# A change to a kernel

A Trainium2 kernel in raw Bass. Each change is traced through the code before it is run; then its result is given, and at the end why.

## The inputs

From the reference program:

~~~python
kernel_name = 'mk_conv_preact_d4_conv_nchw128_r4_c3ca42'
~~~

The reference program's inputs, by name, type and shape:

~~~text
x: float32 [4, 32, 16, 16]
L0_conv_w1: float32 [8, 32]
L0_conv_b1: float32 [8]
L0_conv_bn_gamma: float32 [8]
L0_conv_bn_beta: float32 [8]
L0_conv_bn_mean: float32 [8]
L0_conv_bn_var: float32 [8]
L0_conv_w2: float32 [49, 8]
L0_conv_b2: float32 [49]
L1_conv_conv1_w: float32 [32, 32, 3, 3]
L1_conv_conv1_b: float32 [32]
L1_conv_bn1_g: float32 [32]
L1_conv_bn1_b: float32 [32]
L1_conv_bn1_m: float32 [32]
L1_conv_bn1_v: float32 [32]
L1_conv_off_w: float32 [18, 32, 3, 3]
L1_conv_off_b: float32 [18]
L1_conv_dconv_w: float32 [32, 32, 3, 3]
L1_conv_dconv_b: float32 [32]
L1_conv_bn2_g: float32 [32]
L1_conv_bn2_b: float32 [32]
L1_conv_bn2_m: float32 [32]
L1_conv_bn2_v: float32 [32]
L2_conv_w_d: float32 [5, 32, 32, 1, 9]
L2_conv_w_u: float32 [5, 32, 32, 1, 9]
L2_conv_w_r: float32 [5, 32, 32, 9, 1]
L2_conv_w_l: float32 [5, 32, 32, 9, 1]
L3_conv_gn_weight: float32 [32]
L3_conv_gn_bias: float32 [32]
L3_conv_w1: float32 [64, 32]
L3_conv_b1: float32 [64]
L3_conv_w2: float32 [32, 64]
L3_conv_b2: float32 [32]
~~~

## The kernel

This version passes the check below. Parts that the changes do not touch are left out, as marked.

~~~python
from contextlib import ExitStack
import concourse.bass as bass
from concourse import mybir
F32 = mybir.dt.float32
BF16 = mybir.dt.bfloat16
ALU = mybir.AluOpType
ACT = mybir.ActivationFunctionType
AX = mybir.AxisListType
B, C, H, W = 4, 32, 16, 16
P = B * C
HW = H * W
Q = 32
RANK = 8
K7 = 7
FILTERS = RANK + 1
HALO7 = 8 + K7 - 1
ROWS7 = 11
UNITS7 = 5
HID_BANKS = (1, 2, 0, 1)
TAPS = 9
PAD = H + 2
OFFS = 2 * TAPS * B
NB = 3
STEPS = 20
LANE = 4 * H
DOTS = 4
ROUND = 12582912.0
KNN = 9
LINE = 128
LINES = 2
G = LINES * B
PARTS3 = 3 * KNN * B
SPAN = LINE * LINES
KB = KNN * B
TRIO = 3 * B
VAR, GAMMA, BIAS, MEAN, BETA = (NB * i for i in range(5))
W1R = 5 * NB
GN_W, GN_B, FFN_B2, FFN_B1, EPS, OFF_B = (W1R + RANK * B + i for i in range(6))
NPAR = OFF_B + OFFS
C_AVG, C_PAIR, C_NORM, C_DOTS = 0, P, 2 * P, 2 * P + B
C_BASE = C_DOTS + DOTS * DOTS * B
C_IOTA = C_BASE + 2 * OFFS
NCST = C_IOTA + 16
CB_EYE, CB_NEG, CB_COUNT, CB_TAP, CB_ONE = 0, LINE, 2 * LINE, 2 * LINE + KNN * B, 2 * LINE + KNN * (B + G)
NCB = CB_ONE + LINE
W_OFF, W_DEF = 0, TAPS * OFFS
NW1 = W_DEF + TAPS * P
WARM = (9, 23, 12, 14, 5, 1, 1)
IMAGE_SHARE = {"vector": (0, 7), "scalar": (7, 11), "gpsimd": (11, 12)}
HAT_GROUPS = ((0, 1), (1, 2), (2, 4), (4, 7), (7, 9))
OWN_GROUPS = 1
PAIRED_TAPS = 2
POOL_UNITS = {(6, 1)}
VECTOR_DRAINS = {27, 33, 35}
HAT_AT = {4: 2, 8: 3, 16: 4}
EARLY_STEPS = 4
BORDERS = 2
NT_ROWS = 2 * Q + B
SHIFTS = (1, PAD - 1, PAD, PAD + 1)
NEAR, FAR = 4, 4
SPREAD_BANKS = (2, 5, 2)
ROW_BANKS = (1, 0)
HALVES = (slice(0, P), slice(P, HW))
TURN_BANK = (0, 4)
IMAGE_BANK = 4
Z_BANKS = ((6, 7), (0, 1))
H_BANKS, Y_BANKS = ((5, 6), (7, 1)), (2, 3)
def pieces(step):
    r = H // 2 ** (5 - step % 5)
    if step // 5 % 2:
        r = (H - r) % H
    return [(r, 0, H - r)] + ([(0, H - r, r)] if r else [])
def updates(steps):
    return sum(len(pieces(n)) for n in range(steps))
def build(nc, x_d, par_d, ident_d, taps_d, wconv_d, wa_d, wb_d, wc_d, cst_d, sel_d, sel0_d, cb_d, out_d):
    with ExitStack() as ctx:
        def sb(name, shape, dt=F32):
            return ctx.enter_context(nc.sbuf_tensor(name, shape, dt))
        def sem(name):
            return ctx.enter_context(nc.semaphore(name))
        def view(ap, *dims):
            return bass.AP(ap.tensor, ap.offset, [list(ap.ap[0])] + [list(d) for d in dims])
        ps = ctx.enter_context(nc.psum_tensor("ps", [P, 8, 512], F32))
        par = sb("par", [P, NPAR])
        ident = sb("ident", [P, P])
# ... lines 86 to 101 left out
        x0 = sb("x0", [P, HW])
        x1 = sb("x1", [P, HW])
        x2 = sb("x2", [P, HW])
        x3 = sb("x3", [P, HW])
# ... lines 106 to 110 left out
        g0t = sb("g0t", [P, 2, P])
        f0 = sb("f0", [Q, HW])
        fr0 = sb("fr0", [Q, 2, HW])
        fparts = sb("fparts", [3 * Q, HW], BF16)
        hid = sb("hid", [P, RANK, HW])
        prod3 = sb("prod3", [P, 2 * UNITS7, HW])
        prod0 = prod3[:, :, :].rearrange("p (u r) n -> p u r n", r=2)
        part0 = sb("part0", [P, 8, HW])
        g1x = sb("g1x", [3 * C, B, PAD * W])
        g1 = sb("g1", [P, HW])
        a1x = sb("a1x", [P, 3, PAD * W])
        base = sb("base", [P, 2, OFFS])
        base0 = sb("base0", [P, 2, 2 * B, 16])
        pos = sb("pos", [P, 2, OFFS])
        hats = sb("hats", [P, 2, TAPS, 2 * B, 16])
        mixed = sb("mixed", [P, 2, TAPS * P])
        st = sb("st", [P, 2, 2, B, HW])
        s = sb("s", [P, 2, 2, B, HW])
        r1 = sb("r1", [P, HW])
        g2 = sb("g2", [P, HW])
        yt = sb("yt", [P, B, LANE])
        ytb = sb("ytb", [P, B, LANE])
        g3p = sb("g3p", [P, PAD * PAD])
        maps = sb("maps", [P, 1 + DOTS, PAD * PAD])
        g3c = sb("g3c", [P, HW])
        norm3 = sb("norm3", [P, 3 * Q])
        norms0 = sb("norms0", [3 * Q, PAD * W])
        dots0 = sb("dots0", [P, 2, HW])
        lapw = sb("lapw", [P, 2 * W + LINE])
# ... lines 140 to 170 left out
        v_step, a_step, g_step = sem("v_step"), sem("a_step"), sem("g_step")
        bn_std, zeros_ready = sem("bn_std"), sem("zeros_ready")
        bn_ready, borders_zeroed = sem("bn_ready"), sem("borders_zeroed")
        var_ready, std_ready = sem("var_ready"), sem("std_ready")
        g0_ready, g0_turned, g0t_ready = sem("g0_ready"), sem("g0_turned"), sem("g0t_ready")
        f_done, f_ready, fparts_ready = sem("f_done"), sem("f_ready"), sem("fparts_ready")
        hid_done, hid_ready, filt_done = sem("hid_done"), sem("hid_ready"), sem("filt_done")
        prod0_ready, fold0_ready, sum0_ready = sem("prod0_ready"), sem("fold0_ready"), sem("sum0_ready")
        g1_ready, g1_laid = sem("g1_ready"), sem("g1_laid")
        conv_done, a1_ready = sem("conv_done"), sem("a1_ready")
        a1_left, a1_right, off_done = sem("a1_left"), sem("a1_right"), sem("off_done")
        base_ready = sem("base_ready")
        mixed_done, mixed_ready = sem("mixed_done"), sem("mixed_ready")
        pos_ready, own_hats_ready, dist_ready = sem("pos_ready"), sem("own_hats_ready"), sem("dist_ready")
        early_doubled = sem("early_doubled")
        absd_ready, hats_ready = sem("absd_ready"), sem("hats_ready")
        prod_v, prod_g = sem("prod_v"), sem("prod_g")
        turned, drained_a, drained_v = sem("turned"), sem("drained_a"), sem("drained_v")
        sampled, r1_ready = sem("sampled"), sem("r1_ready")
        g2_ready = sem("g2_ready")
        y_laid = (sem("pair0_laid"), sem("pair1_laid"))
        z_done, band_doubled = sem("z_done"), sem("band_doubled")
        pair_updated = (sem("pair0_updated"), sem("pair1_updated"))
        rows_turned, image_turned = sem("rows_turned"), sem("image_turned")
        sel_zeroed, sel_loaded, sel_ready = sem("sel_zeroed"), sem("sel_loaded"), sem("sel_ready")
        fills_ready, lapw_ready = sem("fills_ready"), sem("lapw_ready")
        g3_ready, g3p_ready, sq_ready, map_v = sem("g3_ready"), sem("g3p_ready"), sem("sq_ready"), sem("map_v")
        g3c_ready, avg_done, avx_ready, lap_done = sem("g3c_ready"), sem("avg_done"), sem("avx_ready"), sem("lap_done")
        norms_done, norms0_ready, norms_turned = sem("norms_done"), sem("norms0_ready"), sem("norms_turned")
        dots_done, dots0_ready, dots_turned = sem("dots_done"), sem("dots0_ready"), sem("dots_turned")
# ... lines 201 to 213 left out
        def group_of(k):
            return next(c for c, (k0, k1) in enumerate(HAT_GROUPS) if k0 <= k < k1)
        def hat_group(c):
            k0, k1 = HAT_GROUPS[c]
            return view(hats[:, 0, k0, 0, 0:1], (TAPS * 8 * 16, 2), (16, 8 * (k1 - k0)), (1, 16))
        def distances(c):
            k0, k1 = HAT_GROUPS[c]
            return (view(pos[:, 0, 8 * k0:8 * k0 + 1], (OFFS, 2), (1, 8 * (k1 - k0)), (0, 16)),
                    view(cst[:, C_IOTA:C_IOTA + 1], (0, 2), (0, 8 * (k1 - k0)), (1, 16)))
        def flat_group(c):
            k0, k1 = HAT_GROUPS[c]
            return view(hats[:, 0, k0, 0, 0:1], (TAPS * 8 * 16, 2), (1, 128 * (k1 - k0)))
        def turn_of(e):
            k, n = e // 4, e % 4
            return (k, n % 2, n // 2) if k < PAIRED_TAPS else (k, n // 2, n % 2)
        def turn_bank(e):
            return 1 + (e + 4) % 6
        def inner(padded):
            return padded[:, 1:1 + H, 1:1 + W]
        def rows(flat):
            return flat.rearrange("p (h w) -> p h w", w=W)
        g3v = g3p[:, :].rearrange("p (h w) -> p h w", w=PAD)
        def to_columns(b, j):
            return (view(g2[Q * b:Q * b + Q, j:j + 1], (4, 4), (W, H)),
                    view(yt[Q * j:Q * j + Q, b, 0:1], (H, 4), (1, H)))
        def to_taps(b, dx):
            frm, to = max(dx - 1, 0), max(1 - dx, 0)
            n = W - abs(dx - 1)
            return (rows(g1[Q * b:Q * b + Q, :])[:, :, frm:frm + n],
                    rows(g1x[C * dx:C * dx + C, b, W:W + HW])[:, :, to:to + n])
        def images(engine):
            share = IMAGE_SHARE[engine]
            return [(n // 3, n % 3) for n in range(*share)]
        def moves(pair, engine):
            share = {"vector": (0, 4), "scalar": (4, 7), "gpsimd": (7, 8)}[engine]
            return [(2 * pair + n // 4, n % 4) for n in range(*share)]
        block = ctx.enter_context(nc.Block())
        @block.sync
        def _(sp):
            sp.dma_start(x0[:, :], x_d).then_inc(x_loaded, 16)
            sp.dma_start(par[:, :], par_d).then_inc(par_loaded, 16)
            sp.dma_start(ident[:, :], ident_d).then_inc(ident_loaded, 16)
            sp.dma_start(taps7[:, 0:4, :, :], taps_d[:, 0:4, :, :]).then_inc(taps_loaded, 16)
            sp.dma_start(sel0[:, :], sel0_d).then_inc(sel0_loaded, 16)
            sp.dma_start(taps7[:, 4:FILTERS, :, :], taps_d[:, 4:FILTERS, :, :]).then_inc(late_taps_loaded, 16)
            sp.dma_start(cst[:, :], cst_d).then_inc(cst_loaded, 16)
            sp.dma_start(wconv[:, :], wconv_d).then_inc(wa_loaded, 16)
            sp.dma_start(wa[:, 0:W_DEF], wa_d[:, 0:W_DEF]).then_inc(wa_loaded, 16)
            sp.dma_start(wa[:, W_DEF:NW1], wa_d[:, W_DEF:NW1]).then_inc(wa_loaded, 16)
            for a in range(4):
                sp.dma_start(wband[Q * a:Q * a + Q, :, a:a + TAPS, :], wb_d).then_inc(band_loaded, 16)
            sp.dma_start(wc[:, :], wc_d).then_inc(wc_loaded, 16)
            sp.dma_start(cb[:, :], cb_d).then_inc(wc_loaded, 16)
            sp.wait_ge(sel_zeroed, 1)
            for r in range(4):
                sp.dma_start(sel16[Q * r:Q * r + TRIO, :], sel_d[0:TRIO, 0:3 * P]).then_inc(sel_loaded, 16)
            for n, pixels in enumerate(HALVES):
                sp.wait_ge(y_ready, n + 1)
                sp.dma_start(out_d[:, pixels], y[:, pixels]).then_inc(stored, 16)
            sp.wait_ge(stored, 32)
        @block.gpsimd
        def _(g):
            own = [0]
            def step(ins):
                own[0] += 1
                ins.then_inc(g_step, 1)
                g.wait_ge(g_step, own[0])
            g.memset(a1x[:, :, :], 0.0).then_inc(borders_zeroed, 1)
            g.wait_ge(prod0_ready, 1)
            step(g.tensor_tensor(part0[:, 1, :], part0[:, 0, :], prod0[:, 0, 0, :], ALU.add))
            g.wait_ge(prod0_ready, 2)
            step(g.tensor_tensor(part0[:, 2, :], part0[:, 1, :], prod0[:, 1, 0, :], ALU.add))
            step(g.tensor_tensor(part0[:, 3, :], part0[:, 2, :], prod0[:, 1, 1, :], ALU.add))
            g.wait_ge(fold0_ready, 1)
            g.tensor_tensor(part0[:, 5, :], part0[:, 3, :], part0[:, 4, :], ALU.add).then_inc(sum0_ready, 1)
            g.wait_ge(borders_zeroed, BORDERS)
            g.wait_ge(g1_ready, 1)
            for b, dx in images("gpsimd"):
                src, dst = to_taps(b, dx)
                g.tensor_copy(dst, src).then_inc(g1_laid, 1)
            g.wait_ge(g1_laid, 3 * B)
            g.wait_ge(cst_loaded, 16)
            g.wait_ge(par_loaded, 16)
            step(g.tensor_tensor(base[:, :, :], cst[:, C_BASE:C_BASE + 2 * OFFS].rearrange("p (a b) -> p a b", a=2),
                                 view(par[:, OFF_B:OFF_B + 1], (0, 2), (1, OFFS)), ALU.add))
            g.tensor_tensor(base0[:, :, :, :], view(base[:, 0, 0:1], (OFFS, 2), (1, 2 * B), (0, 16)),
                            view(cst[:, C_IOTA:C_IOTA + 1], (0, 2), (0, 2 * B), (1, 16)),
                            ALU.subtract).then_inc(base_ready, 1)
            g.wait_ge(base_ready, 1)
            for a in (1, 2):
# ... lines 304 to 307 left out
            def multiply(k, half):
                g.wait_ge(hats_ready, group_of(k) - OWN_GROUPS + 1)
                g.wait_ge(turned, 4 * (k - 1))
                g.tensor_tensor(
                    st[:, k % 2, half, :, :].rearrange("p b (y x) -> p b y x", x=W),
                    view(hats[:, half, k, 0, 0:1], (16, B), (1, H), (0, W)),
                    view(hats[:, half, k, B, 0:1], (16, B), (0, H), (1, W)), ALU.mult).then_inc(prod_g, 1)
# ... lines 315 to 325 left out
            step(g.memset(norm3[:, :], 0.0))
            for dx in range(3):
                g.tensor_copy(norm3[:, Q * dx:Q * dx + B], cst[:, C_NORM:C_NORM + B]).then_inc(fills_ready, 1)
            step(g.memset(lapw[:, :], 0.0))
            g.wait_ge(ident_loaded, 16)
            g.wait_ge(fills_ready, 6)
            step(g.tensor_scalar(neg[:, :], ident[0:B, 0:B], -1.0, None, ALU.mult))
            step(g.tensor_scalar(lapw[:, W:W + LINE], ident[:, :], 4.0 / C, None, ALU.mult))
            step(g.tensor_scalar(lapn[:, :], ident[:, :], -1.0 / C, None, ALU.mult))
            for to in (0, 2 * W):
                band = lapw[:, to:to + LINE]
                step(g.tensor_tensor(band, band, lapn[:, :], ALU.add))
            for n, (to, frm) in enumerate(((W + 1, 0), (W, 1))):
                band = view(lapw[:, to:to + 1], (W, 8), (1, W - 1))
                g.tensor_tensor(band, band, view(lapn[:, frm:frm + 1], (W, 8), (1, W - 1)),
                                ALU.add).then_inc(lapw_ready, 1)
                g.wait_ge(lapw_ready, n + 1)
            g.wait_ge(g2_ready, 1)
            for pair in range(2):
                for b, j in moves(pair, "gpsimd"):
                    src, dst = to_columns(b, j)
                    g.tensor_copy(dst, src).then_inc(y_laid[pair], 1)
            g.wait_ge(mm_ready, 4)
            step(g.tensor_scalar(df[:, 1, :], df[:, 0, :], mm[:, 1:2], mm[:, 3:4], ALU.subtract, ALU.mult))
            step(g.tensor_scalar(df[:, 2, :], df[:, 1, :], 7.0, ROUND, ALU.mult, ALU.add))
            g.tensor_scalar(kn[:, :], df[:, 2, :], ROUND - 1.0, float(KNN), ALU.subtract, ALU.min).then_inc(kn_ready, 1)
            g.wait_ge(gn_ready, 1)
            g.wait_ge(kn_ready, 1)
            g.tensor_scalar(rows(gnout[:, :]), g3v[:, 1:1 + H, 1:1 + W], gn[:, 3:4], par[:, GN_B:GN_B + 1],
                            ALU.mult, ALU.add).then_inc(gnout_ready, 1)
            g.wait_ge(gnout_ready, 1)
# ... lines 357 to 368 left out
        def _(a):
            def norm_std(n):
                a.wait_ge(var_ready, n + 1)
                a.activation(std[:, n:n + 1], mv[:, n, 1:2], ACT.Sqrt,
                             bias=par[:, EPS:EPS + 1]).then_inc(std_ready, 1)
# ... lines 374 to 379 left out
            def zero_edge(edge):
                a.activation(edge.rearrange("p n t c -> p n (t c)"), view(zeros[0:Q, 0:1], (0, STEPS), (1, 3 * C)),
                             ACT.Copy).then_inc(band_zeroed, 1)
            zero_edge(wband[0:Q, :, TAPS:12, :])
            a.wait_ge(bn_ready, 1)
# ... lines 385 to 387 left out
            a.activation(fparts[0:Q, :], ps[0:Q, 0, 0:HW], ACT.Relu, bias=bnshift[0:Q, 0:1],
                         scale=bnscale[0:Q, 0:1]).then_inc(f_ready, 1)
            for i in range(4):
                a.wait_ge(hid_done, i + 1)
                a.activation(hid[:, 2 * i:2 * i + 2, :].rearrange("p r n -> p (r n)"), ps[:, HID_BANKS[i], :],
                             ACT.Copy).then_inc(hid_ready, 1)
            zero_edge(wband[3 * Q:P, :, 0:3, :])
            norm_std(1)
            a.wait_ge(borders_zeroed, BORDERS)
            a.wait_ge(g1_ready, 1)
            for b, dx in images("scalar"):
                src, dst = to_taps(b, dx)
                a.activation(dst, src, ACT.Copy).then_inc(g1_laid, 1)
            a.wait_ge(conv_done, 1)
            a.activation(a1x[:, 1, W:W + HW], ps[:, 0, 0:HW], ACT.Relu, bias=bnshift[:, 1:2],
                         scale=bnscale[:, 1:2]).then_inc(a1_ready, 1)
            a.wait_ge(a1_ready, 1)
            a.activation(rows(a1x[:, 2, W:W + HW])[:, :, 0:W - 1], rows(a1x[:, 1, W:W + HW])[:, :, 1:W],
                         ACT.Copy).then_inc(a1_left, 1)
            def hat(c):
                a.wait_ge(dist_ready, c + 1)
                a.activation(flat_group(c), flat_group(c), ACT.Abs).then_inc(absd_ready, 1)
                a.wait_ge(absd_ready, c - OWN_GROUPS + 1)
                a.activation(flat_group(c), flat_group(c), ACT.Relu, scale=-1.0, bias=1.0).then_inc(hats_ready, 1)
            for b in range(B):
# ... lines 413 to 415 left out
                a.activation(view(mixed[:, 0, TAPS * C * b:TAPS * C * b + 1], (TAPS * P, 2), (1, 8 * C)),
                             ps[:, 1 + b, :].rearrange("p (a b) -> p a b", a=2), ACT.Copy).then_inc(mixed_ready, 1)
            for e in range(4 * TAPS):
                if e == 2:
                    a.wait_ge(mixed_done, B + 1)
                    a.activation(view(mixed[:, 0, 8 * C:8 * C + 1], (TAPS * P, 2), (TAPS * C, B), (1, C)),
                                 ps[:, 0, 0:2 * P].rearrange("p (a b c) -> p a b c", a=2, b=B),
                                 ACT.Copy).then_inc(mixed_ready, 1)
                if e in HAT_AT:
                    hat(HAT_AT[e])
# ... lines 426 to 428 left out
                a.wait_ge(turned, e + 1)
                if k >= 2:
                    a.wait_ge(sampled, 2 * (k - 2) + kb + 1)
                a.activation(s[:, k % 2, kb, 2 * pair:2 * pair + 2, :], ps[:, turn_bank(e), :],
                             ACT.Copy).then_inc(drained_a, 1)
            a.wait_ge(sampled, 2 * TAPS)
            a.activation(r1[:, :], ps[:, 0, 0:HW], ACT.Relu, bias=bnshift[:, 2:3],
                         scale=bnscale[:, 2:3]).then_inc(r1_ready, 1)
            norm_std(2)
            a.wait_ge(g2_ready, 1)
            for pair in range(2):
                for b, j in moves(pair, "scalar"):
                    src, dst = to_columns(b, j)
                    a.activation(dst, src, ACT.Copy).then_inc(y_laid[pair], 1)
            a.wait_ge(band_zeroed, 6)
            a.wait_ge(band_loaded, 64)
            for n in range(EARLY_STEPS, STEPS):
                a.mul(wband[:, n, :, :], wband[:, n, :, :], 2.0).then_inc(band_doubled, 1)
            a.wait_ge(sel_loaded, 64)
            a.activation(sel[:, :], sel16[:, :], ACT.Copy).then_inc(sel_ready, 1)
            norm_std(3)
            a.wait_ge(g3_ready, 1)
            a.activation(rows(g3c[:, :]), g3v[:, 1:1 + H, 1:1 + W], ACT.Copy).then_inc(g3c_ready, 1)
            a.wait_ge(g3p_ready, 3)
            a.activation(maps[:, 0, :], g3p[:, :], ACT.Square).then_inc(sq_ready, 1)
            a.wait_ge(avg_done, 1)
            a.activation(avx[:, :], ps[:, 6, 0:LINES * B], ACT.Copy).then_inc(avx_ready, 1)
            a.wait_ge(norms_done, 1)
            for dx in range(3):
                group = slice(Q * dx, Q * dx + B)
                a.activation(norms0[group, :].rearrange("p (h w) -> p h w", w=W),
                             view(ps[group, 7, dx:dx + 1], (PAD, PAD), (1, W)), ACT.Copy).then_inc(norms0_ready, 1)
            a.wait_ge(dots_done, 1)
            a.activation(dots0[:, :, :].rearrange("p s n -> p (s n)"), ps[:, 1, :], ACT.Copy).then_inc(dots0_ready, 1)
            a.wait_ge(norms_turned, 1)
            a.activation(nn[:, :, :, :].rearrange("p l (y x) b -> p (l y) x b", x=3),
# ... lines 465 to 469 left out
            a.wait_ge(wf_turned, 1)
            a.activation(wrows[:, 0:LINE], ps[:, ROW_BANKS[0], 0:LINE], ACT.Copy).then_inc(wrows_ready, 1)
            a.wait_ge(rden_turned, 1)
            a.activation(rrows[:, :], ps[0:B, 1, HW:2 * HW], ACT.Copy).then_inc(rrows_ready, 1)
            a.wait_ge(r_spread, 1)
            a.activation(rb[:, :], ps[:, 1, 0:HW], ACT.Copy).then_inc(rb_ready, 1)
            for n, pixels in enumerate(HALVES):
                a.wait_ge(h_done, n + 1)
# ... lines 478 to 480 left out
        def _(v):
            own = [0]
            def step(ins):
                own[0] += 1
                ins.then_inc(v_step, 1)
                v.wait_ge(v_step, own[0])
            def stats(n, image):
                step(v.bn_stats(st6[:, n, :], image))
                v.bn_aggr(mv[:, n, :], st6[:, n, :]).then_inc(var_ready, 1)
            def rstd_of(n):
                v.wait_ge(std_ready, n + 1)
                step(v.reciprocal(rstd[:, n:n + 1], std[:, n:n + 1]))
            def normed(n, out, image, signal):
                v.wait_ge(var_ready, n + 1)
                rstd_of(n)
                v.tensor_scalar(out, image, mv[:, n, 0:1], rstd[:, n:n + 1], ALU.subtract,
                                ALU.mult).then_inc(signal, 1)
            v.memset(zeros[:, :], 0.0).then_inc(zeros_ready, 1)
            v.memset(g1x[:, :, :], 0.0).then_inc(borders_zeroed, 1)
            v.wait_ge(x_loaded, 16)
            stats(0, x0[:, :])
            normed(0, g0[:, :], x0[:, :], g0_ready)
            v.wait_ge(par_loaded, 16)
            v.wait_ge(bn_std, 1)
            step(v.reciprocal(bnrec[:, :], bnstd[:, :]))
            step(v.tensor_tensor(bnscale[:, :], bnrec[:, :], par[:, GAMMA:GAMMA + NB], ALU.mult))
            step(v.tensor_tensor(bnt[:, :], par[:, BIAS:BIAS + NB], par[:, MEAN:MEAN + NB], ALU.subtract))
            step(v.tensor_tensor(bnrec[:, :], bnt[:, :], bnscale[:, :], ALU.mult))
            v.tensor_tensor(bnshift[:, :], bnrec[:, :], par[:, BETA:BETA + NB], ALU.add).then_inc(bn_ready, 1)
# ... lines 510 to 521 left out
            for i in range(1, UNITS7):
                n = 2 if i < UNITS7 - 1 else 1
                v.wait_ge(filt_done, i + 1)
                v.wait_ge(hid_ready, min(i + 1, 4))
# ... lines 526 to 530 left out
                                    ALU.add).then_inc(fold0_ready, 1)
            v.wait_ge(prod0_ready, UNITS7 - 1)
            step(v.tensor_tensor(part0[:, 6, :], prod0[:, 3, 0, :], prod0[:, 3, 1, :], ALU.add))
            v.wait_ge(prod0_ready, UNITS7)
            step(v.tensor_tensor(part0[:, 7, :], part0[:, 6, :], prod0[:, 4, 0, :], ALU.add))
            v.wait_ge(sum0_ready, 1)
            step(v.tensor_tensor(x1[:, :], part0[:, 7, :], part0[:, 5, :], ALU.add))
            stats(1, x1[:, :])
            v.wait_ge(borders_zeroed, BORDERS)
            normed(1, g1[:, :], x1[:, :], g1_ready)
            v.wait_ge(g1_ready, 1)
            for b, dx in images("vector"):
                src, dst = to_taps(b, dx)
                v.tensor_copy(dst, src).then_inc(g1_laid, 1)
            v.wait_ge(a1_ready, 1)
            v.tensor_copy(rows(a1x[:, 0, W:W + HW])[:, :, 1:W],
                          rows(a1x[:, 1, W:W + HW])[:, :, 0:W - 1]).then_inc(a1_right, 1)
            v.wait_ge(off_done, 1)
            v.wait_ge(base_ready, 1)
            v.tensor_tensor(hat_group(0), view(ps[:, 7, 0:1], (OFFS, 2), (1, 2 * B), (0, 16)),
                            base0[:, :, :, :], ALU.add).then_inc(dist_ready, 1)
            v.tensor_tensor(pos[:, :, :], ps[:, 7, 0:2 * OFFS].rearrange("p (a b) -> p a b", a=2),
                            base[:, :, :], ALU.add).then_inc(pos_ready, 1)
            def distance(c):
                dist, grid = distances(c)
                v.wait_ge(pos_ready, 1)
                v.tensor_tensor(hat_group(c), dist, grid, ALU.subtract).then_inc(dist_ready, 1)
            def own_hats(c):
                bits = flat_group(c).bitcast(mybir.dt.uint32)
                v.wait_ge(dist_ready, c + 1)
                step(v.tensor_scalar(bits, bits, 0x7FFFFFFF, None, ALU.bitwise_and))
                v.tensor_scalar(flat_group(c), flat_group(c), 1.0, 1.0, ALU.min,
                                ALU.subtract).then_inc(own_hats_ready, 1)
            def drain(e):
                k, kb, pair = turn_of(e)
                v.wait_ge(turned, e + 1)
                if k >= 2:
                    v.wait_ge(sampled, 2 * (k - 2) + kb + 1)
                v.tensor_copy(s[:, k % 2, kb, 2 * pair:2 * pair + 2, :],
                              ps[:, turn_bank(e), :].rearrange("p (a b) -> p a b", a=2)).then_inc(drained_v, 1)
            def multiply(k, half, low, count):
                c = group_of(k)
                v.wait_ge(*((own_hats_ready, c + 1) if c < OWN_GROUPS else (hats_ready, c - OWN_GROUPS + 1)))
                if k >= 2:
                    v.wait_ge(turned, 4 * (k - 1))
                v.tensor_tensor(
                    st[:, k % 2, half, low:low + count, :].rearrange("p b (y x) -> p b y x", x=W),
                    view(hats[:, half, k, low, 0:1], (16, count), (1, H), (0, W)),
                    view(hats[:, half, k, B + low, 0:1], (16, count), (0, H), (1, W)), ALU.mult).then_inc(prod_v, 1)
# ... lines 580 to 595 left out
                    if e // 4 == k - 1:
                        drain(e)
            for e in sorted(VECTOR_DRAINS):
                if e // 4 == TAPS - 1:
                    drain(e)
            v.wait_ge(r1_ready, 1)
            step(v.tensor_tensor(x2[:, :], x1[:, :], r1[:, :], ALU.add))
            stats(2, x2[:, :])
            normed(2, g2[:, :], x2[:, :], g2_ready)
            v.wait_ge(g2_ready, 1)
            for pair in range(2):
                for b, j in moves(pair, "vector"):
                    src, dst = to_columns(b, j)
                    v.tensor_copy(dst, src).then_inc(y_laid[pair], 1)
            for n in range(STEPS):
                tens = yt if n < STEPS // 2 else ytb
                for pair in range(2):
                    v.wait_ge(z_done, 2 * n + pair + 1)
                    for frm, to, count in pieces(n):
                        lanes = view(tens[:, 2 * pair, to:to + 1], (H, 8), (1, count))
                        v.scalar_tensor_tensor(out=lanes, in0=view(ps[:, Z_BANKS[n >= STEPS // 2][pair], frm:frm + 1], (H, 8), (1, count)),
                                               scalar=0.0, in1=lanes, op0=ALU.max,
                                               op1=ALU.add).then_inc(pair_updated[pair], 1)
                if n == STEPS // 2 - 1:
                    for pair in range(2):
                        v.wait_ge(rows_turned, pair + 1)
                        v.tensor_copy(view(ytb[:, 2 * pair, 0:1], (4, Q), (1, 4)),
                                      view(ps[:, TURN_BANK[pair], 0:1], (1, Q), (512, 4))
                                      ).then_inc(y_laid[pair], 1)
            v.wait_ge(image_turned, 2)
            step(v.tensor_tensor(x3[:, :].rearrange("p (g i w) -> p g i w", i=4, w=W),
# ... lines 627 to 631 left out
            v.tensor_copy(view(g3v[:, 0, 1:2], (17 * PAD, 2), (1, W)),
                          view(g3v[:, 2, 1:2], (13 * PAD, 2), (1, W))).then_inc(g3p_ready, 1)
            v.tensor_copy(view(g3v[:, 1, 0:1], (PAD, H), (17, 2)),
                          view(g3v[:, 1, 2:3], (PAD, H), (13, 2))).then_inc(g3p_ready, 1)
            v.tensor_copy(view(g3v[:, 0, 0:1], (17 * PAD, 2), (17, 2)),
                          view(g3v[:, 2, 2:3], (13 * PAD, 2), (13, 2))).then_inc(g3p_ready, 1)
            v.wait_ge(g3p_ready, 3)
            for m, off in enumerate(SHIFTS):
# ... lines 640 to 644 left out
            step(v.tensor_scalar(df[:, 0, :].bitcast(mybir.dt.uint32), ps[0:B, 6, HW:2 * HW].bitcast(mybir.dt.uint32),
                                 0x7FFFFFFF, None, ALU.bitwise_and))
            v.tensor_reduce(mm[:, 0:1], df[:, 0, :], AX.X, ALU.max).then_inc(mm_ready, 1)
            v.tensor_reduce(mm[:, 1:2], df[:, 0, :], AX.X, ALU.min).then_inc(mm_ready, 1)
            v.wait_ge(mm_ready, 2)
# ... lines 650 to 658 left out
            def some_k(tensor, k, count):
                return view(tensor[:, B * k:B * k + 1], (KB, LINES), (B, count), (1, B))
# ... lines 661 to 694 left out
            for c in range(3):
                v.wait_ge(wb_done, c + 1)
                v.tensor_tensor(view(prod3[:, c, 0:1], (3 * HW, 3), (W, H), (1, W)),
                                view(ps[:, SPREAD_BANKS[c], 0:1], (512, 3), (W, H), (1, W)),
                                view(g3p[:, c:c + 1], (PAD, 3), (PAD, H), (1, W)), ALU.mult).then_inc(p3_ready, 1)
            v.wait_ge(p3_ready, 3)
            v.tensor_tensor(sum3[:, 4, :], prod3[:, 2, :], prod3[:, 5, :], ALU.add).then_inc(sum_v, 1)
# ... lines 702 to 707 left out
            for n, pixels in enumerate(HALVES):
                v.wait_ge(h_done, n + 1)
                v.tensor_scalar(hff[:, 1, pixels], ps[:, H_BANKS[n][1], 0:P], par[:, FFN_B1:FFN_B1 + 1], 0.0,
                                ALU.add, ALU.max).then_inc(h_v, 1)
            for n, pixels in enumerate(HALVES):
                v.wait_ge(xe_ready, n + 1)
# ... lines 714 to 717 left out
        def _(t):
            def keep_warm(count, bank):
                for _ in range(count):
                    t.matmul(ps[:, bank, :], zeros[:, 0:P], zeros[:, :], start=True, stop=True)
# ... lines 722 to 729 left out
            t.matmul(ps[0:Q, 0, 0:HW], par[:, W1R:W1R + RANK * B], g0[:, :], start=True,
                     stop=True).then_inc(f_done, 1)
            def filters(i):
                n = 2 if i < UNITS7 - 1 else 1
                out = ps[:, 3 + i, 0:n * HW].rearrange("p (r y x) -> p r y x", r=n, x=W)
                for half in range(2):
                    lo = 3 if half == 0 else 0
                    y0 = 0 if half == 0 else H - ROWS7
                    last = t.matmul(out[:, :, y0:y0 + ROWS7, :], g0t[:, half, :],
                                    taps7[:, 2 * i:2 * i + n, lo:lo + ROWS7, :],
                                    start=(half == 0), stop=(half == 1), skip_group_check=True)
                last.then_inc(filt_done, 1)
            def spread(i):
                if i == 3:
                    t.wait_ge(hid_ready, 1)
                for j in range(2):
                    r = 2 * i + j
                    last = t.matmul(ps[:, HID_BANKS[i], HW * j:HW * j + HW], sel0[:, P * r:P * r + P], fparts[:, :],
                                    start=True, stop=True)
                last.then_inc(hid_done, 1)
            t.wait_ge(g0t_ready, 1)
# ... lines 751 to 755 left out
            for i in range(3):
                spread(i)
            t.wait_ge(late_taps_loaded, 16)
            filters(2)
            spread(3)
            filters(3)
            filters(4)
            t.wait_ge(hid_ready, 4)
            keep_warm(WARM[1], 1)
            t.wait_ge(wa_loaded, 48)
            t.wait_ge(g1_laid, 3 * B)
            for dy in range(3):
                for b in range(B):
                    last = t.matmul(ps[Q * b:Q * b + Q, 0, 0:HW], wconv[:, C * dy:C * dy + C],
                                    g1x[:, b, W * dy:W * dy + HW], start=(dy == 0), stop=(dy == 2))
            last.then_inc(conv_done, 1)
            t.wait_ge(a1_ready, 1)
            for dx in (1, 0, 2):
                if dx == 0:
                    t.wait_ge(a1_right, 1)
                if dx == 2:
                    t.wait_ge(a1_left, 1)
                for dy in range(3):
                    col = W_OFF + OFFS * (3 * dy + dx)
                    for half in range(2):
                        at = (8 * half + dy) * W
# ... lines 782 to 800 left out
            def drained(e):
                v_count = sum(d <= e for d in VECTOR_DRAINS)
                if e in VECTOR_DRAINS:
                    t.wait_ge(drained_v, v_count)
                else:
                    t.wait_ge(drained_a, e + 1 - v_count)
            def products_of(k, pair):
                if k < PAIRED_TAPS:
                    t.wait_ge(prod_v, 4 * k + 2 * pair + 2)
                    return
                done = [(i, h) for i in range(PAIRED_TAPS, k + 1) for h in range(2)]
                pool = sum(u in POOL_UNITS for u in done)
                t.wait_ge(prod_v, 4 * PAIRED_TAPS + len(done) - pool)
                if (k, 0) in POOL_UNITS or (k, 1) in POOL_UNITS:
                    t.wait_ge(prod_g, pool)
            def turn_hats(e):
                k, kb, pair = turn_of(e)
                products_of(k, pair)
                if 2 <= e < 6:
                    t.wait_ge(mixed_ready, e - 1)
                if e >= 6:
                    drained(e - 6)
                for i in range(2):
                    for half in range(2):
                        last = t.transpose(ps[:, turn_bank(e), HW * i + P * half:HW * i + P * half + P],
                                           st[:, k % 2, half, 2 * pair + i, P * kb:P * kb + P], ident[:, :])
                last.then_inc(turned, 1)
            def sample(k):
                for kb in range(2):
                    for e in range(4 * k, 4 * k + 4):
                        if turn_of(e)[1] == kb:
                            drained(e)
                    for b in range(B):
                        col = TAPS * C * b + C * k
                        last = t.matmul(ps[Q * b:Q * b + Q, 0, 0:HW], mixed[:, kb, col:col + C],
                                        s[:, k % 2, kb, b, :], start=(k == 0 and kb == 0),
                                        stop=(k == TAPS - 1 and kb == 1))
                    last.then_inc(sampled, 1)
# ... lines 839 to 849 left out
            def turn_rows(pair):
                t.wait_ge(pair_updated[pair], updates(STEPS // 2))
                for n in range(16):
                    j, i = n % 4, (n + n // 4) % 4
                    last = t.matmul(ps[Q * i:Q * i + Q, TURN_BANK[pair] + j, 0:Q],
                                    ident[Q * j:Q * j + Q, Q * j:Q * j + Q],
                                    view(yt[Q * j:Q * j + Q, 2 * pair, i:i + 1], (LANE, 2), (4, 4), (H, 4)),
                                    start=True, stop=True)
                last.then_inc(rows_turned, 1)
            def turn_image(pair):
                t.wait_ge(pair_updated[pair], updates(STEPS))
                for n in range(8):
                    i, b = n % 4, 2 * pair + (n + n // 4) % 2
                    last = t.matmul(ps[Q * b:Q * b + Q, IMAGE_BANK + i, 0:LANE],
                                    ident[Q * i:Q * i + Q, Q * i:Q * i + Q], ytb[Q * i:Q * i + Q, b, :],
                                    start=True, stop=True)
                last.then_inc(image_turned, 1)
            t.wait_ge(r1_ready, 1)
            keep_warm(WARM[2], 7)
            for n in range(STEPS):
                tens = yt if n < STEPS // 2 else ytb
                if n == 0:
                    t.wait_ge(early_doubled, EARLY_STEPS)
                if n == EARLY_STEPS:
                    t.wait_ge(band_doubled, STEPS // 2 - EARLY_STEPS)
                if n == STEPS // 2:
                    t.wait_ge(band_doubled, STEPS - EARLY_STEPS)
                if n == STEPS // 2:
                    for pair in range(2):
                        turn_rows(pair)
                for pair in range(2):
                    if n % (STEPS // 2) == 0:
                        t.wait_ge(y_laid[pair], 8 if n == 0 else 8 + 1)
                    else:
                        t.wait_ge(pair_updated[pair], updates(n))
                    for d in (0, -1, 1):
                        frm, to, count = max(d, 0), max(-d, 0), 4 - abs(d)
                        for low in (0, 64):
                            at = 4 * (1 - d) + low // Q
                            last = t.matmul(
                                ps[low:low + 64, Z_BANKS[n >= STEPS // 2][pair], 0:2 * LANE].rearrange(
                                    "p (b n) -> p b n", b=2)[:, :, H * to:H * (to + count)],
                                wband[:, n, at:at + 2, :].rearrange("p a c -> p (a c)"),
                                tens[:, 2 * pair:2 * pair + 2, H * frm:H * (frm + count)],
                                start=(d == 0), stop=(d == 1), skip_group_check=True)
                    last.then_inc(z_done, 1)
            for pair in range(2):
                turn_image(pair)
            keep_warm(WARM[3], 0)
            t.wait_ge(g3c_ready, 1)
            for half in range(2):
                last = t.matmul(ps[:, 6, B * half:B * half + B], g3c[:, HALVES[half]],
                                cst[:, C_NORM:C_NORM + B], start=True, stop=True)
            last.then_inc(avg_done, 1)
            t.wait_ge(sq_ready, 1)
            t.matmul(ps[0:3 * Q, 7, 0:PAD * PAD], norm3[:, :], maps[:, 0, :], start=True,
                     stop=True).then_inc(norms_done, 1)
            t.wait_ge(avx_ready, 1)
            t.wait_ge(lapw_ready, 2)
            for half in range(2):
                last = t.matmul(ps[0:B, 6, HW + 112 * half:HW + 112 * half + 144], avx[:, B * half:B * half + B],
                                lapw[:, W - W * half:W - W * half + 144], start=(half == 0), stop=(half == 1),
                                skip_group_check=True)
            last.then_inc(lap_done, 1)
            for m, off in enumerate(SHIFTS):
                t.wait_ge(map_v, m + 1)
                last = t.matmul(ps[Q * m:Q * m + B, 1, :], cst[:, C_NORM:C_NORM + B],
                                view(maps[:, 1 + m, PAD + 1 - off:PAD + 2 - off], (off, 2), (PAD, H), (1, W)),
                                start=True, stop=True)
            last.then_inc(dots_done, 1)
            t.wait_ge(norms0_ready, 3)
            for half in range(2):
                for dy in range(3):
                    at, frm = NT_ROWS * (3 * half + dy), P * half + W * dy
                    last = t.transpose(ps[:, 0, at:at + NT_ROWS], norms0[0:NT_ROWS, frm:frm + P],
                                       ident[0:NT_ROWS, 0:NT_ROWS])
            last.then_inc(norms_turned, 1)
            t.wait_ge(dots0_ready, 1)
# ... lines 928 to 935 left out
            t.matmul(ps[:, 7, 0:1], cst[:, C_PAIR:C_PAIR + P], gn[:, 0:1], start=True,
                     stop=True).then_inc(gn_paired, 1)
            t.wait_ge(mm_ready, 1)
            t.wait_ge(wc_loaded, 32)
# ... lines 940 to 943 left out
            def rank(o):
                n = (KNN - o) * B
                for k, sign in ((0, CB_EYE), (o, CB_NEG)):
                    last = t.matmul(view(ps[:, 6, B * k:B * k + 1], (KB, LINES), (1, n)), cb[:, sign:sign + LINE],
                                    view(above[:, o - 1, 0:1], (KB, LINES), (1, n)),
                                    start=False, stop=False, skip_group_check=True)
                return last
# ... lines 951 to 963 left out
            for half in range(2):
                t.wait_ge(wf_ready, half + 1)
                t.transpose(ps[:, ROW_BANKS[half], 0:LINE], wf[:, half, :], ident[:, :]).then_inc(wf_turned, 1)
            keep_warm(WARM[6], 7)
            def spread3(c):
                for r in range(3):
                    last = t.matmul(ps[:, SPREAD_BANKS[c] + r, 0:HW],
                                    sel[Q * r:Q * r + Q, P * c:P * c + P], wrows[Q * r:Q * r + Q, :],
                                    start=True, stop=True)
                last.then_inc(wb_done, 1)
            def hidden(n, image, first):
                for b in range(B):
                    i, j = b // 2, b % 2
                    last = t.matmul(ps[64 * j:64 * j + 64, H_BANKS[n][i], 0:P],
                                    wc[C * b:C * b + C, P * i + 64 * j:P * i + 64 * j + 64], image[C * b:C * b + C, HALVES[n]],
                                    start=first, stop=not first, skip_group_check=True)
                return last
# ... lines 981 to 990 left out
            t.wait_ge(rrows_ready, 1)
            t.matmul(ps[:, 1, 0:HW], sel[0:B, 0:P], rrows[:, :], start=True, stop=True).then_inc(r_spread, 1)
            def add3(term, first=False, last=False):
                return t.matmul(ps[:, 0, 0:HW], ident[:, :], term, start=first, stop=last)
# ... lines 995 to 1002 left out
            t.wait_ge(sum_v, 2)
            add3(sum3[:, 2, :], last=True).then_inc(acc3_done, 1)
            t.wait_ge(rb_ready, 1)
            hidden(1, gnout, True)
# ... lines 1007 to 1018 left out
def kernel(**inputs):
# ... lines 1020 to 1025 left out
    def per_channel(a):
        return np.tile(a, B)[:, None]
    def per_map(a):
        return np.concatenate([np.repeat(a, B), np.ones(P - RANK * B, f32)])[:, None]
# ... lines 1030 to 1039 left out
    ] + [w1.reshape(P, RANK * B), per_channel(f['L3_conv_gn_weight']),
         per_channel(f['L3_conv_gn_bias']), per_channel(f['L3_conv_b2']),
         np.tile(f['L3_conv_b1'], 2)[:, None],
         np.full((P, 1), 1e-5, f32), np.tile(off_b, (P, 1))], 1)
# ... lines 1044 to 1097 left out
    args = [nc.dram_tensor(k, a.shape, F32 if a.dtype == f32 else BF16, kind="ExternalInput").ap()
            for k, a in arrays.items()]
    out = nc.dram_tensor("out", (P, HW), F32, kind="ExternalOutput").ap()
# ... lines 1101 to 1104 left out
~~~

## The check

Each version is built for the chip and then run in the instruction-level simulator with its race detector on. The run must end, and the outputs must be finite and agree with the reference within bounds. A version can fail by a data race, a semaphore race, a deadlock, NaN or inf, wrong values, a read of memory that it has not written, or a refusal by the build. The simulator fills memory that was never written with NaN and refuses most reads of bytes that still belong to an earlier tile.

## Change 1, to the kernel above

~~~diff
--- before.py
+++ after.py
@@ -45,8 +45,9 @@
 NCB = CB_ONE + LINE
 W_OFF, W_DEF = 0, TAPS * OFFS
 NW1 = W_DEF + TAPS * P
-WARM = (9, 23, 12, 14, 5, 1, 1)
-IMAGE_SHARE = {"vector": (0, 7), "scalar": (7, 11), "gpsimd": (11, 12)}
+WARM = (9, 17, 9, 14, 5, 1, 1)
+SHIFT_BANK = 3
+COLUMN_BANK = 2
 HAT_GROUPS = ((0, 1), (1, 2), (2, 4), (4, 7), (7, 9))
 OWN_GROUPS = 1
 PAIRED_TAPS = 2
@@ -54,7 +55,7 @@
 VECTOR_DRAINS = {27, 33, 35}
 HAT_AT = {4: 2, 8: 3, 16: 4}
 EARLY_STEPS = 4
-BORDERS = 2
+BORDERS = 3
 NT_ROWS = 2 * Q + B
 SHIFTS = (1, PAD - 1, PAD, PAD + 1)
 NEAR, FAR = 4, 4
@@ -117,7 +118,7 @@
         prod0 = prod3[:, :, :].rearrange("p (u r) n -> p u r n", r=2)
         part0 = sb("part0", [P, 8, HW])
         g1x = sb("g1x", [3 * C, B, PAD * W])
-        g1 = sb("g1", [P, HW])
+        g1p = sb("g1p", [P, H, PAD])
         a1x = sb("a1x", [P, 3, PAD * W])
         base = sb("base", [P, 2, OFFS])
         base0 = sb("base0", [P, 2, 2 * B, 16])
@@ -188,6 +189,7 @@
         turned, drained_a, drained_v = sem("turned"), sem("drained_a"), sem("drained_v")
         sampled, r1_ready = sem("sampled"), sem("r1_ready")
         g2_ready = sem("g2_ready")
+        g1_shifted, columns_turned = sem("g1_shifted"), sem("columns_turned")
         y_laid = (sem("pair0_laid"), sem("pair1_laid"))
         z_done, band_doubled = sem("z_done"), sem("band_doubled")
         pair_updated = (sem("pair0_updated"), sem("pair1_updated"))
@@ -233,20 +235,6 @@
         def rows(flat):
             return flat.rearrange("p (h w) -> p h w", w=W)
         g3v = g3p[:, :].rearrange("p (h w) -> p h w", w=PAD)
-        def to_columns(b, j):
-            return (view(g2[Q * b:Q * b + Q, j:j + 1], (4, 4), (W, H)),
-                    view(yt[Q * j:Q * j + Q, b, 0:1], (H, 4), (1, H)))
-        def to_taps(b, dx):
-            frm, to = max(dx - 1, 0), max(1 - dx, 0)
-            n = W - abs(dx - 1)
-            return (rows(g1[Q * b:Q * b + Q, :])[:, :, frm:frm + n],
-                    rows(g1x[C * dx:C * dx + C, b, W:W + HW])[:, :, to:to + n])
-        def images(engine):
-            share = IMAGE_SHARE[engine]
-            return [(n // 3, n % 3) for n in range(*share)]
-        def moves(pair, engine):
-            share = {"vector": (0, 4), "scalar": (4, 7), "gpsimd": (7, 8)}[engine]
-            return [(2 * pair + n // 4, n % 4) for n in range(*share)]
         block = ctx.enter_context(nc.Block())
         @block.sync
         def _(sp):
@@ -286,12 +274,7 @@
             step(g.tensor_tensor(part0[:, 3, :], part0[:, 2, :], prod0[:, 1, 1, :], ALU.add))
             g.wait_ge(fold0_ready, 1)
             g.tensor_tensor(part0[:, 5, :], part0[:, 3, :], part0[:, 4, :], ALU.add).then_inc(sum0_ready, 1)
-            g.wait_ge(borders_zeroed, BORDERS)
             g.wait_ge(g1_ready, 1)
-            for b, dx in images("gpsimd"):
-                src, dst = to_taps(b, dx)
-                g.tensor_copy(dst, src).then_inc(g1_laid, 1)
-            g.wait_ge(g1_laid, 3 * B)
             g.wait_ge(cst_loaded, 16)
             g.wait_ge(par_loaded, 16)
             step(g.tensor_tensor(base[:, :, :], cst[:, C_BASE:C_BASE + 2 * OFFS].rearrange("p (a b) -> p a b", a=2),
@@ -340,11 +323,6 @@
                 g.tensor_tensor(band, band, view(lapn[:, frm:frm + 1], (W, 8), (1, W - 1)),
                                 ALU.add).then_inc(lapw_ready, 1)
                 g.wait_ge(lapw_ready, n + 1)
-            g.wait_ge(g2_ready, 1)
-            for pair in range(2):
-                for b, j in moves(pair, "gpsimd"):
-                    src, dst = to_columns(b, j)
-                    g.tensor_copy(dst, src).then_inc(y_laid[pair], 1)
             g.wait_ge(mm_ready, 4)
             step(g.tensor_scalar(df[:, 1, :], df[:, 0, :], mm[:, 1:2], mm[:, 3:4], ALU.subtract, ALU.mult))
             step(g.tensor_scalar(df[:, 2, :], df[:, 1, :], 7.0, ROUND, ALU.mult, ALU.add))
@@ -394,10 +372,9 @@
             zero_edge(wband[3 * Q:P, :, 0:3, :])
             norm_std(1)
             a.wait_ge(borders_zeroed, BORDERS)
-            a.wait_ge(g1_ready, 1)
-            for b, dx in images("scalar"):
-                src, dst = to_taps(b, dx)
-                a.activation(dst, src, ACT.Copy).then_inc(g1_laid, 1)
+            a.wait_ge(g1_shifted, 2)
+            a.activation(g1x[:, 2:4, W:W + HW], ps[0:3 * C, SHIFT_BANK + 2:SHIFT_BANK + 4, 0:HW],
+                         ACT.Copy).then_inc(g1_laid, 1)
             a.wait_ge(conv_done, 1)
             a.activation(a1x[:, 1, W:W + HW], ps[:, 0, 0:HW], ACT.Relu, bias=bnshift[:, 1:2],
                          scale=bnscale[:, 1:2]).then_inc(a1_ready, 1)
@@ -435,11 +412,6 @@
             a.activation(r1[:, :], ps[:, 0, 0:HW], ACT.Relu, bias=bnshift[:, 2:3],
                          scale=bnscale[:, 2:3]).then_inc(r1_ready, 1)
             norm_std(2)
-            a.wait_ge(g2_ready, 1)
-            for pair in range(2):
-                for b, j in moves(pair, "scalar"):
-                    src, dst = to_columns(b, j)
-                    a.activation(dst, src, ACT.Copy).then_inc(y_laid[pair], 1)
             a.wait_ge(band_zeroed, 6)
             a.wait_ge(band_loaded, 64)
             for n in range(EARLY_STEPS, STEPS):
@@ -497,6 +469,7 @@
                                 ALU.mult).then_inc(signal, 1)
             v.memset(zeros[:, :], 0.0).then_inc(zeros_ready, 1)
             v.memset(g1x[:, :, :], 0.0).then_inc(borders_zeroed, 1)
+            v.memset(g1p[:, :, :], 0.0).then_inc(borders_zeroed, 1)
             v.wait_ge(x_loaded, 16)
             stats(0, x0[:, :])
             normed(0, g0[:, :], x0[:, :], g0_ready)
@@ -537,11 +510,9 @@
             step(v.tensor_tensor(x1[:, :], part0[:, 7, :], part0[:, 5, :], ALU.add))
             stats(1, x1[:, :])
             v.wait_ge(borders_zeroed, BORDERS)
-            normed(1, g1[:, :], x1[:, :], g1_ready)
-            v.wait_ge(g1_ready, 1)
-            for b, dx in images("vector"):
-                src, dst = to_taps(b, dx)
-                v.tensor_copy(dst, src).then_inc(g1_laid, 1)
+            normed(1, g1p[:, :, 1:1 + W], rows(x1[:, :]), g1_ready)
+            v.wait_ge(g1_shifted, 1)
+            v.tensor_copy(g1x[:, 0:2, W:W + HW], ps[0:3 * C, SHIFT_BANK:SHIFT_BANK + 2, 0:HW]).then_inc(g1_laid, 1)
             v.wait_ge(a1_ready, 1)
             v.tensor_copy(rows(a1x[:, 0, W:W + HW])[:, :, 1:W],
                           rows(a1x[:, 1, W:W + HW])[:, :, 0:W - 1]).then_inc(a1_right, 1)
@@ -602,11 +573,10 @@
             step(v.tensor_tensor(x2[:, :], x1[:, :], r1[:, :], ALU.add))
             stats(2, x2[:, :])
             normed(2, g2[:, :], x2[:, :], g2_ready)
-            v.wait_ge(g2_ready, 1)
             for pair in range(2):
-                for b, j in moves(pair, "vector"):
-                    src, dst = to_columns(b, j)
-                    v.tensor_copy(dst, src).then_inc(y_laid[pair], 1)
+                v.wait_ge(columns_turned, pair + 1)
+                v.tensor_copy(yt[:, 2 * pair:2 * pair + 2, :],
+                              ps[:, COLUMN_BANK + 2 * pair:COLUMN_BANK + 2 * pair + 2, 0:LANE]).then_inc(y_laid[pair], 1)
             for n in range(STEPS):
                 tens = yt if n < STEPS // 2 else ytb
                 for pair in range(2):
@@ -762,8 +732,15 @@
             filters(4)
             t.wait_ge(hid_ready, 4)
             keep_warm(WARM[1], 1)
+            t.wait_ge(g1_ready, 1)
+            for b in range(B):
+                for dx in range(3):
+                    last = t.matmul(ps[C * dx:C * dx + C, SHIFT_BANK + b, 0:HW], ident[C * b:C * b + C, C * b:C * b + C],
+                                    g1p[C * b:C * b + C, :, dx:dx + W], start=True, stop=True)
+                if b % 2 == 1:
+                    last.then_inc(g1_shifted, 1)
             t.wait_ge(wa_loaded, 48)
-            t.wait_ge(g1_laid, 3 * B)
+            t.wait_ge(g1_laid, 2)
             for dy in range(3):
                 for b in range(B):
                     last = t.matmul(ps[Q * b:Q * b + Q, 0, 0:HW], wconv[:, C * dy:C * dy + C],
@@ -866,6 +843,13 @@
                 last.then_inc(image_turned, 1)
             t.wait_ge(r1_ready, 1)
             keep_warm(WARM[2], 7)
+            t.wait_ge(g2_ready, 1)
+            for pair in range(2):
+                for n in range(8):
+                    b, j = 2 * pair + n % 2, (n // 2 + n) % 4
+                    last = t.matmul(ps[Q * j:Q * j + Q, COLUMN_BANK + b, 0:LANE], ident[Q * b:Q * b + Q, Q * b:Q * b + Q],
+                                    view(g2[Q * b:Q * b + Q, j:j + 1], (4, 4), (W, H)), start=True, stop=True)
+                last.then_inc(columns_turned, 1)
             for n in range(STEPS):
                 tens = yt if n < STEPS // 2 else ytb
                 if n == 0:
@@ -879,7 +863,7 @@
                         turn_rows(pair)
                 for pair in range(2):
                     if n % (STEPS // 2) == 0:
-                        t.wait_ge(y_laid[pair], 8 if n == 0 else 8 + 1)
+                        t.wait_ge(y_laid[pair], 1 if n == 0 else 2)
                     else:
                         t.wait_ge(pair_updated[pair], updates(n))
                     for d in (0, -1, 1):
~~~

### Trace

1. The hunks in order.
 - Constants: `WARM` counts drop, `IMAGE_SHARE` goes, `SHIFT_BANK = 3` and `COLUMN_BANK = 2` arrive, `BORDERS` goes from 2 to 3.
 - `g1` [P, 256] becomes `g1p` [P, 16, 18]. Semaphores `g1_shifted` and `columns_turned` are added. `to_columns`, `to_taps`, `images` and `moves` are removed.
 - GpSimd loses its image copies, the `borders_zeroed` and `g1_laid` waits, and the `g2_ready` wait with its column copies.
 - ScalarE copies PSUM banks 5 and 6 into `g1x[:, 2:4]`, and loses its column copies.
 - VectorE zeroes `g1p`, normalises into its middle, copies banks 3 and 4 into `g1x[:, 0:2]`, and copies banks 2 to 5 into `yt`.
 - TensorE gains twelve shift matmuls and sixteen column matmuls; its `g1_laid` and `y_laid` thresholds become 2, and 1 then 2.

2. Do the shift matmuls compute what the copies did? The old copy for dx=0 had frm=0, to=1, n=15, so g1x[x] = g1[x-1] with column 0 left zero. The new operand is `g1p[C * b:C * b + C, :, dx:dx + W]`, and `g1p[1+x]` holds g1[x], so element x is g1[x+dx-1]. For dx=0 this is g1[x-1] with pad column 0 at x=0. For dx=1 it is g1[x]. For dx=2, x=15 reads pad column 17. The output partitions are 32dx to 32dx+31 in bank 3+b, matching the old `C * dx`. The stationary block is the diagonal block of `ident`, an identity. The values agree.

3. Is the operand shape legal? The moving operand is [32, 16, 16] and the output [32, 256], equal counts. The passing `turn_rows` pairs a flat 32-column output with a three-level free view, so the builder accepts such a pair. Operand partitions are 32b and output partitions 32dx, at 0/32/64/96. 256 fp32 fit one bank.

4. Do different row tiles meet in one bank? The Trainium skill's PSUM page says writes from different row tiles of one tiling mode into one bank and quadrant, with no synchronization between them, collide. Here bank 3+b is written only from row tile 32b: b=0 bank 3, b=1 bank 4, b=3 bank 6. The three dx writes are different quadrants of that bank. No meeting.

5. Are banks 3 to 6 free when the shifts begin? `filters(i)` wrote banks 3 to 7, read into `prod0` by VectorE (its printed wait is `filt_done`; the multiply lines are left out). VectorE waits on `prod0_ready` up to `UNITS7`, forms `x1`, and only then signals `g1_ready`. TensorE has `t.wait_ge(g1_ready, 1)` before the shifts, so those reads have ended. Banks 0 to 2 hold `hid`, and are not touched by the shifts.

6. Is `g1p` written before it is read? VectorE does `v.memset(g1p[:, :, :], 0.0)` with an increment, and `normed(1, g1p[:, :, 1:1 + W], rows(x1[:, :]), g1_ready)` runs after its own wait for `borders_zeroed` at 3. Increments: GpSimd's `a1x`, VectorE's `g1x` and `g1p`, total 3 = `BORDERS`. Waiting for the full total cannot be met by a subset. Both operands of the normalise are [P, 16, 16].

7. Is `ident` loaded for TensorE at this new read? The wait is in lines left out near the first transposes (the `g0_turned` region); no printed line shows it. It was needed before `turn_hats` in the passing kernel, and the `g0` turn precedes the shifts by its place; the verdict takes no finding from it.

8. Drain of the shifts. `g1_shifted` rises after b=1 and after b=3. VectorE waits for 1 and reads banks 3 and 4; matmuls complete in program order, so the six matmuls for b=0,1 have landed. TensorE may then be writing banks 5 and 6, different banks. ScalarE waits for 2 and reads 5 and 6. Partitions 0 to 95 and columns 0 to 255 of all four banks have been written. Destinations `g1x[:, 0:2]` and `[:, 2:4]` are disjoint, and both engines waited for the zeroing. `t.wait_ge(g1_laid, 2)` is the sum of both increments. The border rows were zeroed before `g1_ready`, so the convolution sees them.

9. Do later writers of banks 1 to 6 wait for these reads? The convolution goes to bank 0 after `g1_laid`; everything behind it on TensorE follows both copies. Closed.

10. What did the removed GpSimd waits protect? Next come `base` and `base0`, from `cst` and `par`, both waited for. Neither touches `g1x`. The `a1x` zeroing still counts in `borders_zeroed`, for which ScalarE waits before writing `a1x`; VectorE writes `a1x` after that. Removing `g2_ready` exposes only `mm_ready` at 4, a much later event. On ScalarE the removed `g2_ready` wait precedes the `wband` doubling, which keeps its `band_zeroed` and `band_loaded` waits.

11. Column matmuls, pair 0, (n: b, j): 0: 0,0; 1: 1,1; 2: 0,3; 3: 1,0; 4: 0,2; 5: 1,3; 6: 0,1; 7: 1,2. Each b gets all four j. Pair 1 repeats with b=2,3. Output is quadrant j of bank 2+b, columns 0 to 63. The view `(4, 4), (W, H)` reads g2[j + 4i + 16y] at position 16i + y, just the contiguous 64 that `to_columns` wrote. Bank 2+b has a single row tile b, so no collision.

12. Are banks 2 to 5 free? They were turn banks. `sample` calls `drained(e)` for every e, `r1` waits for `sampled` at 18, and TensorE waits for `r1_ready` before the columns. Closed: the ScalarE and VectorE drains precede. `g2` is covered by `t.wait_ge(g2_ready, 1)`.

13. Pair 0's copy reads banks 2 and 3 after `columns_turned` 1 while TensorE writes 4 and 5. The first step writes bank 6 after `y_laid[0]` is 1, while VectorE may read 4 and 5. Z banks 6 and 7 do not overlap 2 to 5.

14. Is there a VectorE read after its own write of `yt`? `scalar_tensor_tensor` reads `lanes` after `z_done`, whose matmul waited for `y_laid[pair]`; so a semaphore path orders it. At step 10 the threshold is 2: one from the column copy, one from the `ytb` copy. `turn_rows` overwrites banks 2 to 5 after `pair_updated`, thus after the copies.

15. Can a cycle form? VectorE signals `g1_ready`, waits for TensorE's `g1_shifted`; TensorE waits only for `hid_ready` and `g1_ready` before it. Later VectorE signals `g2_ready` and waits for `columns_turned`, and TensorE waits only for `r1_ready` and `g2_ready`. ScalarE's `norm_std(2)` is ahead of nothing it needs from these. No cycle. `g1p` adds 128 bytes per partition; the total cannot be formed.

16. Weighing: no fault was found. The riskiest access is the shift into banks 3 to 6 that the filters used, closed by `t.wait_ge(g1_ready, 1)`; the unseen `ident` wait remains a small doubt. The forecast is that the check is passed.

Verdict before the run: it passes the check (chance of passing: 90 in 100).

### Result

The version failed with a data race.

~~~text
RaceCondition: Single-core race (core 0)
READ(norm3) without proper synchronization with prior op WRITE(norm3) which is Pool instruction #26, but this READ is only synchronized with Pool instructions through #22.
Prior Instruction I-117 :  PL Memset out=[dt.float32@norm3_set:[[96, 128], [1, 96]]] mode=Const constant=0  update:S[g_step]++1
Current Instruction I-1578 :  PE Matmult wait:S[sq_ready]>=1 out=[dt.float32@ps_set+3584:[[4096, 96], [1, 324]]] in=[dt.float32@maps_set:[[1620, 128], [1, 324]], dt.float32@norm3_set:[[96, 128], [1, 96]]] start_tensor_calc=True stop_tensor_calc=True tile_size=(128, 128) tile_position=(0, 0)  update:S[norms_done]++1
~~~

## Trying a fix

The READ is TensorE's `norms_done` matmul, I-1578, which waits only for `sq_ready`. The WRITE is Pool's `step(g.memset(norm3[:, :], 0.0))`, Pool #26; TensorE knows Pool only through #22. Previously the matmul was ordered by `y_laid`: GpSimd made its column copies after the `norm3` fills and `lapw`, and TensorE waited for 8 copies per pair. Removing GpSimd's copies and making the threshold 1 cut that edge. `g_step` is awaited only by Pool, and TensorE's `lapw_ready` wait stands after this matmul. The repair needs an event behind the memset and the three copies: `lapw_ready` at 2 follows Pool's `fills_ready` wait. Placing it before the column matmuls also restores the old ordering for ScalarE and VectorE through `norms_done` and `z_done`, likely needed by fills in the left-out lines.

~~~diff
--- before.py
+++ after.py
@@ -845,4 +845,5 @@
             keep_warm(WARM[2], 7)
             t.wait_ge(g2_ready, 1)
+            t.wait_ge(lapw_ready, 2)
             for pair in range(2):
                 for n in range(8):
~~~

Exactly two `lapw_ready` increments exist in the printed lines, both behind Pool's fills, so the new wait orders the memset and the copies before the `norm3` read. No cycle is expected: the old `y_laid` wait already required Pool to be past `lapw` at this point. No memory or semaphore is added. What remains is a second lost ordering among left-out lines, such as one reached through the removed `g1_laid` waits; that risk is modest. Chance of passing: 88 in 100.

The patched version passed the check.

The run confirms that an earlier `t.wait_ge(lapw_ready, 2)` orders the `norm3` read, and no second fault showed; the patched version was not run on a chip. It cures the fault and keeps the change. It orders more than the read needs: the column matmuls, which read neither `lapw` nor `norm3`, now wait for Pool's `lapw` work, as the `y_laid` wait made the first step do before the change. The same wait just before the `norms_done` matmul would order that read too. The benefit to left-out fills was a guess.

## Why change 1 failed

The rule, from the message, is that a read needs synchronisation with the prior write. Before the change, Pool's share of `y_laid` supplied it for `norm3`, a buffer that the column copies never touched.

The Trainium skill's architecture overview calls engines independent and unsynchronised concurrent access a real hazard, so a chip has no order here either. The memset comes long before the read, so actual corruption is likely rare; not run.

The trace in hindsight. Step 10 went wrong. It asked what the removed Pool waits protected and concluded "Removing `g2_ready` exposes only `mm_ready` at 4". It looked at what Pool itself waits for and never at what Pool's `y_laid` increment told TensorE. Steps 13 to 15 checked the new thresholds only for `yt`, bank order and cycles, so step 16's "no fault was found" is false too.

The printed code showed the loss: list Pool's earlier writes (`norm3`, `lapw`) and find each reader's wait. `lapw` has `lapw_ready` before its matmul; `norm3` has no such wait, and `fills_ready` is waited for on Pool alone in the printed lines.

Step 14 holds: the banks of `turn_rows` include the column banks, and `pair_updated` orders them after the column copies. Step 16's remaining doubt about `ident` was not the reported fault.

To carry over. When a change removes an engine's increments from a shared semaphore, list that engine's earlier writes and reads. Check that every other engine that reads or overwrites those bytes is still ordered after them, by its own wait or through another engine, even for buffers the change does not touch.
